# A change to a kernel

A Trainium2 kernel in raw Bass. Each change is traced through the code before it is run; then its result is given, and at the end why.

## The inputs

From the reference program:

~~~python
kernel_name = 'mk_xattn_ffn_d2_seqx_r8_28faa9'
~~~

The reference program's inputs, by name, type and shape:

~~~text
x: float32 [4, 512, 128]
ctx_1024: float32 [4, 77, 128]
mask_BxSxS2_ik0: int32 [4, 512, 77]
L0_xattn_fm_w: float32 [8, 8]
L0_xattn_fm_b: float32 [8]
L0_xattn_fc_w: float32 [128, 256]
L0_xattn_fc_b: float32 [128]
L0_ffn_gate_W: float32 [128, 8]
L0_ffn_W1: float32 [8, 128, 64]
L0_ffn_b1: float32 [8, 64]
L0_ffn_W2: float32 [8, 64, 128]
L0_ffn_b2: float32 [8, 128]
L0_ffn_Ws1: float32 [128, 64]
L0_ffn_bs1: float32 [64]
L0_ffn_Ws2: float32 [64, 128]
L0_ffn_bs2: float32 [128]
L0_ffn_route_scale: float32 []
L1_xattn_Wq: float32 [128, 128]
L1_xattn_bq: float32 [128]
L1_xattn_Wk: float32 [128, 128]
L1_xattn_bk: float32 [128]
L1_xattn_Wv: float32 [128, 128]
L1_xattn_bv: float32 [128]
L1_xattn_Wo: float32 [128, 128]
L1_xattn_bo: float32 [128]
L1_ffn_gate_w: float32 [8, 128]
L1_ffn_gate_up_w: float32 [8, 1024, 128]
L1_ffn_down_w: float32 [8, 128, 512]
~~~

## The kernel

This version passes the check below. Parts that the changes do not touch are left out, as marked.

~~~python
from contextlib import ExitStack
import concourse.bass as bass
from concourse import mybir
F32 = mybir.dt.float32
F32R = mybir.dt.float32r
BF16 = mybir.dt.bfloat16
I32 = mybir.dt.int32
ALU = mybir.AluOpType
ACT = mybir.ActivationFunctionType
AX = mybir.AxisListType
P = 128
NB, SEQ, D = 4, 512, 128
NI = SEQ // P
KEYS = 77
HEADS, HD, FD = 16, 8, 16
HH = HEADS // 2
HK = HH * KEYS
NC = -(-HK // P)
E0, H0 = 8, 64
E1, F1 = 8, 512
WR = 3
NT = NB * NI
CH = 2
ROWS = NT * P
NBLK = CH * NT + E1 - 1
EPS = 1e-5
BIG = 3.0e38
SCALE = float(D) ** -0.5
NJ = 2 * NC
LAG = 2
RING = 5
STEPS = NB * NJ + LAG
UNITS = 2 * NI
UNIT = HH * (FD + 1)
AV_BANKS = (3, 6, 7)
UNIT_GROUPS = ((0, 3), (3, 4), (4, 6), (6, 8))
EARLY = 2
HOT_DVE = 27
VAL_DVE = 8
XR = 4
UNROLL = 8
PACK = 6
LOOP0 = 4
LOOP1 = LOOP0 + (NBLK - 1 - LOOP0) // UNROLL * UNROLL
def max_banks(b, j):
    return 6 if b == 0 and j % 2 else 4
def chunks_of_step(m):
    c = m - LAG
    if not 0 < c < NB * NJ or c % NJ == 0:
        return []
    return [c - 1, c] if c % NJ == 1 else [c]
def chunk_rows(c):
    return min(P, HK - c * P)
def chunk_heads(c):
    first = c * P // KEYS
    last = (c * P + chunk_rows(c) - 1) // KEYS
    return first, last + 1
def two_layer_kernel(nc, A, out):
    with ExitStack() as ctx:
        def sem(name):
            return ctx.enter_context(nc.semaphore(name))
        def sb(name, shape, dt=F32, at=ctx):
            return at.enter_context(nc.sbuf_tensor(name, shape, dt))
        ps = ctx.enter_context(nc.psum_tensor("ps", [P, 8, 512], F32))
        bank = [ps[:, i, :] for i in range(8)]
# ... lines 66 to 111 left out
        KT = sb("KT", [P, NB * KEYS], at=l0)
        VT = sb("VT", [P, NB * KEYS], at=l0)
# ... lines 114 to 141 left out
        on = sb("on", [P, NI, HEADS * FD], at=l0)
        onT = sb("onT", [P, NI, 2, P], at=l0)
        l0.close()
        mlp = ExitStack()
        hraw = sb("hraw", [P, 2, SEQ], at=mlp)
        hg = sb("hg", [P, 2, 4, SEQ], at=mlp)
        hs = sb("hs", [H0, 2, SEQ], at=mlp)
        gT3 = sb("gT3", [3 * E0, NB, SEQ], BF16, at=mlp)
        mlp.close()
        r_hot = sb("r_hot", [P, CH * NT, P], BF16)
        b_val = sb("b_val", [P, CH * NT, 2, NBLK], BF16)
        slots = ExitStack()
        b_hot = sb("b_hot", [P, CH * NT, NBLK], BF16, at=slots)
        slots.close()
        gl = sb("gl", [P, 2, F1])
        hh = sb("hh", [P, 2, F1])
        hhT = sb("hhT", [P, 2, 4, P])
        xg = sb("xg", [P, XR, D])
        xghi = sb("xghi", [P, 2, P], F32R)
        xglo = sb("xglo", [P, 2, P], F32R)
        yb = sb("yb", [P, 2, D])
        sc = sb("sc", [P, 2, NI, KEYS])
        scm = sb("scm", [P, 2, NI])
        pr = sb("pr", [P, NB, NI, KEYS])
        prT = sb("prT", [KEYS, 2, SEQ])
        srec = sb("srec", [P, 2, NI])
        upn = sb("upn", [P, WR, 2 * F1])
        uphi = sb("uphi", [P, E1 * 2 * F1], F32R)
        uplo = sb("uplo", [P, E1 * 2 * F1], F32R)
        dnT = sb("dnT", [P, E1 * F1])
        onehot = sb("onehot", [P, CH, NT, E1])
        wgt = sb("wgt", [P, CH, NT])
        cnt = sb("cnt", [P, NT + 1, E1], BF16)
        lower = sb("lower", [P, P], BF16)
        onesb = sb("onesb", [P, P], BF16)
        before = sb("before", [P, E1, E1])
        iota_n = sb("iota_n", [P, E1, NT])
        iota_k = sb("iota_k", [P, NBLK])
        iota_r = sb("iota_r", [P, P], BF16)
        tile_q = sb("tile_q", [P, CH * NT], BF16)
        p_one = sb("p_one", [P, 1])
# ... lines 183 to 194 left out
        m_k = sc[0:1, :, :, :].rearrange("p s i k -> p (s i k)")[:, 0:NBLK * E1].rearrange("p (k e) -> p k e", e=E1)
        m_kf = sb("m_kf", [1, NBLK])
        blk_e = sb("blk_e", [1, NBLK], I32)
        m_pack = sb("m_pack", [1, NBLK])
        blk_es = sb("blk_es", [1, NBLK + PACK], I32)
        inv = sb("inv", [P, 2, NBLK])
        row_f = sb("row_f", [P, 3, NBLK])
        src_row = sb("src_row", [P, NBLK], I32)
        dst_row = sb("dst_row", [P, NBLK], I32)
        yc = dnT[:, :].rearrange("p (b c i d) -> p b c i d", b=NB, c=CH, i=NI)
        xn_dram = nc.dram_tensor("xn_dram", (ROWS, D), F32, kind="Internal").ap()
        y_dram = nc.dram_tensor("y_dram", (CH * ROWS + NBLK * P, D), F32, kind="Internal").ap()
        XT2 = (0, 1, 7, 1)
        XT3 = (5, 5, 5, 1)
        def load_sem(name):
            return sem("ld_" + name)
        ld_x = [load_sem(f"x{b}") for b in range(NB)]
        ld_ctx, ld_fm, ld_w, ld_small, ld_mask = (load_sem(n) for n in ("ctx", "fm", "w", "small", "mask"))
        ld_up = [load_sem(f"up{e}") for e in range(E1)]
        ld_dn = [load_sem(f"dn{e}") for e in range(E1)]
        stored = sem("stored")
        pool_ident, pool_const, pool_mask, pool_ind, pool_kb = (sem("pool_" + n) for n in ("ident", "const", "mask", "ind", "kb"))
        pool_kbf = sem("pool_kbf")
        pool_xb, pool_rstd = sem("pool_xb"), sem("pool_rstd")
        dve_c, dve_link = sem("dve_c"), sem("dve_link")
        pe_ctxT, pe_fm, pe_kz, pe_kv, pe_ak, pe_vt = (sem("pe_" + n) for n in ("ctxT", "fm", "kz", "kv", "ak", "vt"))
        dve_ctxT, dve_fmT, dve_Wz, dve_kf, dve_kb = (sem("dve_" + n) for n in ("ctxT", "fmT", "Wz", "kf", "kb"))
        act_kv, act_ak = (sem("act_" + n) for n in ("kv", "ak"))
        act_kf, act_vx = sem("act_kf"), sem("act_vx")
        dve_mv, dve_xn, pe_xT, xT_ready = sem("dve_mv"), sem("dve_xn"), sem("pe_xT"), sem("act_xT")
        dve_route = sem("dve_route")
        pe_z, act_qhi, act_q, dve_q = sem("pe_z"), sem("act_qhi"), sem("act_q"), sem("dve_q")
        pe_max, dve_max, dve_nm, pe_nmT, act_nmT = (sem(n) for n in ("pe_max", "dve_max", "dve_nm", "pe_nmT", "act_nmT"))
        pe_sc, act_ex, pe_av, dve_on, pe_onT, act_onT, pe_fc = (
            sem(n) for n in ("pe_sc", "act_ex", "pe_av", "dve_on", "pe_onT", "act_onT", "pe_fc"))
        dve_x = sem("dve_x")
        pe_lg, act_lg, dve_g, pe_gT, dve_gT, pe_G, pe_h, act_h, dve_hg, pe_y = (
            sem(n) for n in ("pe_lg", "act_lg", "dve_g", "pe_gT", "dve_gT", "pe_G", "pe_h", "act_h", "dve_hg", "pe_y"))
        pe_s1, dve_s1, act_s1, pe_pT, act_pT, pe_o1 = (sem(n) for n in ("pe_s1", "dve_s1", "act_s1", "pe_pT", "act_pT", "pe_o1"))
        act_uphi, dve_uplo = sem("act_uphi"), sem("dve_uplo")
        dve_cnt, pe_rank, dve_hot, pe_inv, dve_idx = (sem(n) for n in ("dve_cnt", "pe_rank", "dve_hot", "pe_inv", "dve_idx"))
        pe_xg, dve_xg, pe_up, act_gl, dve_h, pe_hT, act_hT, pe_y1, dve_y1 = (
            sem(n) for n in ("pe_xg", "dve_xg", "pe_up", "act_gl", "dve_h", "pe_hT", "act_hT", "pe_y1", "dve_y1"))
        dve_posf, dve_bhot, dve_rhot, pool_rhot = (sem(n) for n in ("dve_posf", "dve_bhot", "dve_rhot", "pool_rhot"))
        dve_bval, act_bval, pool_bval = (sem(n) for n in ("dve_bval", "act_bval", "pool_bval"))
        xn_stored = sem("xn_stored")
        gathered = [sem(f"gathered{r}") for r in range(XR)]
        scattered = [sem("scattered0"), sem("scattered1")]
        y_loaded = [sem(f"y_loaded{b}") for b in range(NB)]
        act_y, dve_y, dve_out, pool_out = sem("act_y"), sem("dve_y"), sem("dve_out"), sem("pool_out")
        x_dram = A["x"].rearrange("b (i p) d -> b p i d", p=P)
        out_dram = out.rearrange("b (i p) d -> b p i d", p=P)
        mask_dram = A["mask_BxSxS2_ik0"].rearrange("b (i p) k -> b p i k", p=P)
        def row(name):
            return A[name].rearrange("(a n) -> a n", a=1)
        def col(name):
            return A[name].rearrange("(n a) -> n a", a=1)
        def everywhere(name, n=P):
            return A[name].partition_broadcast(n)
        block = ctx.enter_context(nc.Block())
        N_SMALL = 14
        N_FM = 2
        N_W = 9
        @block.sync
        def _(sp):
            sp.dma_start(ctx_tok[:, :, :], A["ctx_1024"].rearrange("b k d -> k b d")).then_inc(ld_ctx, 16)
            sp.dma_start(fm[:, 0:HD], A["L0_xattn_fm_w"]).then_inc(ld_fm, 16)
            sp.dma_start(fm[:, HD:HD + 1], col("L0_xattn_fm_b")).then_inc(ld_fm, 16)
# ... lines 263 to 278 left out
            sp.dma_start(b1[:, :], A["L0_ffn_b1"].rearrange("(c a) h -> (a h) c", a=2),
                         allow_slow_non_contiguous=True).then_inc(ld_small, 16)
            sp.dma_start(bs1[:, :], col("L0_ffn_bs1")).then_inc(ld_small, 16)
            for t in range(3):
                sp.dma_start(b2[E0 * t:E0 * t + E0, :], A["L0_ffn_b2"]).then_inc(ld_small, 16)
            sp.dma_start(route_scale[:, :], A["L0_ffn_route_scale"].partition_broadcast(P)).then_inc(ld_small, 16)
            for b in range(NB):
                sp.dma_start(mask_i[:, b, :].rearrange("p (i k) -> p i k", i=NI), mask_dram[b]).then_inc(ld_mask, 16)
            sp.wait_ge(pe_fc, NB)
            sp.wait_ge(dve_on, len(UNIT_GROUPS) * NB)
            sp.wait_ge(act_onT, NB * NI)
            sp.wait_ge(pool_mask, 3)
            for e in range(E1):
                if e >= WR:
                    sp.wait_ge(dve_uplo, 2 * (e - WR + 1))
                sp.dma_start(upn[:, e % WR, :], A["L1_ffn_gate_up_w"][:, e, :]).then_inc(ld_up[e], 16)
                sp.dma_start(dnT[:, e * F1:(e + 1) * F1], A["L1_ffn_down_w"][:, e, :]).then_inc(ld_dn[e], 16)
            for b in range(NB):
                sp.wait_ge(dve_xn, (3 * NB + b + 1) * NI)
                sp.dma_start(xn_dram[b * SEQ:(b + 1) * SEQ, :].rearrange("(i p) d -> p i d", p=P), xn[:, b, :, :]).then_inc(xn_stored, 16)
            for s in range(2):
                sp.wait_ge(scattered[s], 16 * ((NBLK - s + 1) // 2))
            for b in range(NB):
                for c in range(CH):
                    sp.dma_start(yc[:, b, c, :, :],
                                 y_dram[c * ROWS + b * SEQ:c * ROWS + (b + 1) * SEQ, :].rearrange("(i p) d -> p i d", p=P))\
                        .then_inc(y_loaded[b], 16)
            for b in range(NB):
                if b < NB - 1:
                    sp.wait_ge(pool_out, b + 1)
                else:
                    sp.wait_ge(dve_out, 1)
                sp.dma_start(out_dram[b], x[:, b, :, :]).then_inc(stored, 16)
            sp.wait_ge(stored, 16 * NB)
        def wide(ap, *shape):
            return ap.to_broadcast(list(shape))
        @block.gpsimd
        def _(g):
            link = [0]
            def ordered(ins):
                link[0] += 1
                ins.then_inc(pool_const, 1)
                g.wait_ge(pool_const, link[0])
            def band(t, pattern, mult, width, base=0):
                ordered(g.affine_select(out=t, in_=t, compare_op=ALU.is_ge, fill=0.0, base=base,
                                        pattern=pattern, channel_multiplier=mult))
                ordered(g.affine_select(out=t, in_=t, compare_op=ALU.is_ge, fill=0.0, base=width - 1 - base,
                                        pattern=[[-s, n] for s, n in pattern], channel_multiplier=-mult))
            def layernorm_rstd(k):
                for b in range(NB):
                    g.wait_ge(dve_mv, k * NB + b + 1)
                    ordered(g.tensor_scalar(rstd[:, b, :], mv[:, b, :, 1], EPS, None, ALU.add))
                    g.tensor_tensor(rstd[:, b, :], rstd[:, b, :], neghalf[:, :], ALU.pow).then_inc(pool_rstd, 1)
            def add_bias(k):
                for b in range(NB):
                    if k == 0:
                        g.wait_ge(ld_x[b], 16)
                        g.wait_ge(ld_small, 16 * N_SMALL)
                    else:
                        g.wait_ge(dve_x, (k - 1) * NB + b + 1)
                    g.tensor_tensor(xb[:, b, :, :], x[:, b, :, :], wide(biases[:, k:k + 1, :], P, NI, D), ALU.add)\
                        .then_inc(pool_xb, 1)
# ... lines 341 to 348 left out
            band(isgn[:, :, 0, :], [[0, HH], [-1, HD]], 1, 1)
            g.tensor_scalar(isgn[:, :, 1, :], isgn[:, :, 0, :], -1.0, None, ALU.mult).then_inc(pool_mask, 1)
            g.tensor_scalar(mask16[:, 1, :], mask16[:, 0, :], -1.0, None, ALU.mult).then_inc(pool_mask, 1)
            ordered(g.memset(neghalf[:, :], -0.5))
            layernorm_rstd(0)
# ... lines 354 to 374 left out
            ordered(g.iota(iota8[:, :, :], pattern=[[0, NT], [-1, E0]], base=E0, channel_multiplier=0,
                           allow_small_or_imprecise_dtypes=True))
            for part in range(3):
                ordered(g.memset(selGt[:, part, :], 1.0))
# ... lines 379 to 399 left out
            layernorm_rstd(3)
            def const(t, value=None, **iota):
                if value is not None:
                    ordered(g.memset(t, value))
                else:
                    ordered(g.iota(t, allow_small_or_imprecise_dtypes=True, **iota))
            const(lower[:, :], 1.0)
            ordered(g.affine_select(out=lower[:, :], in_=lower[:, :], compare_op=ALU.is_gt, fill=0.0, base=0,
                                    pattern=[[1, P]], channel_multiplier=-1))
            const(onesb[:, :], 1.0)
            const(cnt[:, NT, :], 0.0)
            const(before[:, :, :], 1.0)
            ordered(g.affine_select(out=before[:, :, :], in_=before[:, :, :], compare_op=ALU.is_gt, fill=0.0, base=0,
                                    pattern=[[1, E1], [-1, E1]], channel_multiplier=0))
            const(iota_n[:, :, :], pattern=[[0, E1], [P, NT]], base=0, channel_multiplier=0)
            const(iota_k[:, :], pattern=[[1, NBLK]], base=0, channel_multiplier=0)
            const(iota_r[:, :], pattern=[[1, P]], base=0, channel_multiplier=0)
            const(tile_q[:, :], pattern=[[1, CH * NT]], base=0, channel_multiplier=0)
            const(p_one[:, :], pattern=[[0, 1]], base=1, channel_multiplier=1)
            g.iota(pad_row[:, :], pattern=[[P, NBLK]], base=CH * ROWS + 1, channel_multiplier=1,
                   allow_small_or_imprecise_dtypes=True).then_inc(pool_mask, 1)
            def gather(k):
                if k >= XR:
                    g.wait_ge(pe_xg, k - XR + 1)
                g.indirect_dma_start(xg[:, k % XR, :], None, xn_dram,
                                     bass.IndirectOffsetOnAxis(ap=src_row[:, k:k + 1], axis=0)).then_inc(gathered[k % XR], 16)
            def scatter(k):
                g.wait_ge(dve_y1, k + 1)
                g.indirect_dma_start(y_dram, bass.IndirectOffsetOnAxis(ap=dst_row[:, k:k + 1], axis=0),
                                     yb[:, k % 2, :], None).then_inc(scattered[k % 2], 16)
            g.wait_ge(dve_posf, 1)
            for n in range(HOT_DVE, CH * NT):
                if n == HOT_DVE + 2:
                    g.wait_ge(dve_bhot, 1)
                    g.tensor_tensor(b_val[:, VAL_DVE:, 0, :], b_hot[:, VAL_DVE:, :],
                                    wide(tile_q[:, VAL_DVE:].unsqueeze(2), P, CH * NT - VAL_DVE, NBLK), ALU.mult).then_inc(pool_bval, 1)
                g.tensor_scalar(r_hot[:, n, :], iota_r[:, :], m_posf[:, 0, n:n + 1], None, ALU.is_equal).then_inc(pool_rhot, 1)
            g.wait_ge(dve_idx, 1)
            g.wait_ge(xn_stored, 16 * NB)
            for k in range(NBLK):
                gather(k)
                if k >= XR + 2:
                    scatter(k - XR - 2)
            for k in range(NBLK - XR - 2, NBLK):
                scatter(k)
            for b in range(NB - 1):
                g.wait_ge(dve_y, (b + 1) * NI)
                g.wait_ge(act_y, (b + 1) * NI)
                g.tensor_tensor(x[:, b, :, :], x[:, b, :, :], yc[:, b, 1, :, :], ALU.add).then_inc(pool_out, 1)
        @block.vector
        def _(v):
            link = [0]
            routed = [0]
            def step(ins):
                if routed[0]:
                    routed[0] += 1
                    ins.then_inc(dve_route, 1)
                else:
                    link[0] += 1
                    ins.then_inc(dve_link, 1)
            def settle():
                if routed[0] > 1:
                    v.wait_ge(dve_route, routed[0] - 1)
                else:
                    v.wait_ge(dve_link, link[0])
            def layernorm_stats(b):
                for i in range(NI):
                    step(v.bn_stats(stats[:, b, i, :], x[:, b, i, :]))
                settle()
                for i in range(NI):
                    ins = v.bn_aggr(mv[:, b, i, :], stats[:, b, i, :])
                    if i < NI - 1:
                        step(ins)
                settle()
                ins.then_inc(dve_mv, 1)
            def layernorm_apply(k, b):
                v.wait_ge(pool_rstd, k * NB + b + 1)
                for i in range(NI):
                    v.tensor_scalar(xn[:, b, i, :], x[:, b, i, :], mv[:, b, i, 0:1], rstd[:, b, i:i + 1],
                                    ALU.subtract, ALU.mult).then_inc(dve_xn, 1)
            def first_best(t0, t1, src, best, onehot_):
                t, n = slice(t0, t1), t1 - t0
                def w(i):
                    return wide(r_m[:, i, t].unsqueeze(2), P, n, E0)
# ... lines 484 to 493 left out
            def second_best(t0, t1):
                t = slice(t0, t1)
                step(v.scalar_tensor_tensor(out=r_a[:, t, :], in0=r_o1[:, t, :], scalar=-BIG, in1=r_s[:, t, :],
                                            op0=ALU.mult, op1=ALU.add))
                settle()
                first_best(t0, t1, r_a, 2, r_o2)
            def best_weights(t0, t1):
                m, t = r_m, slice(t0, t1)
                step(v.tensor_tensor(m[:, 4, t], m[:, 0, t], m[:, 2, t], ALU.add))
                settle()
                step(v.reciprocal(m[:, 5, t], m[:, 4, t]))
                settle()
                step(v.tensor_tensor(m[:, 0, t], m[:, 0, t], m[:, 5, t], ALU.mult))
                step(v.tensor_tensor(m[:, 2, t], m[:, 2, t], m[:, 5, t], ALU.mult))
                settle()
# ... lines 509 to 546 left out
            def max_of(b, j):
                i, half = divmod(j, 2)
                pair = max_banks(b, j)
                v.wait_ge(pe_max, b * 2 * NI + j + 1)
                v.tensor_reduce(mx[:, b % 2, i, half * HH:half * HH + HH].rearrange("p (a h) -> p a h", a=2),
                                ps[:, pair:pair + 2, 0:HK // 2].rearrange("p a (h k) -> p a h k", h=HH // 2),
                                AX.X, ALU.max).then_inc(dve_max, 1)
            def negate_max(b):
# ... lines 555 to 557 left out
                m, r = mx[:, b % 2], nmr[:, b % 2]
                step(v.tensor_scalar(nm[:, b % 2, :, 0, :], m, -1.0, None, ALU.mult))
                settle()
                step(v.scalar_tensor_tensor(out=r, in0=m, scalar=-1.0, in1=nm[:, b % 2, :, 0, :], op0=ALU.mult, op1=ALU.subtract))
# ... lines 562 to 578 left out
            def gate_scores(part, t0, t1):
                t = slice(t0, t1)
                v.wait_ge(act_lg, part + 1)
                step(v.tensor_scalar(r_s[:, t, :], r_s[:, t, :], 1.0, None, ALU.add))
                settle()
                step(v.reciprocal(r_s[:, t, :], r_s[:, t, :]))
                settle()
                step(v.tensor_scalar(r_s[:, t, :], r_s[:, t, :], route_scale[:, 0:1], None, ALU.mult))
                settle()
            def gate_parts(t0, t1):
                t, n = slice(t0, t1), t1 - t0
                step(v.tensor_tensor(r_o1[:, t, :], r_o1[:, t, :], wide(r_m[:, 0, t].unsqueeze(2), P, n, E0), ALU.mult))
                step(v.tensor_tensor(r_o2[:, t, :], r_o2[:, t, :], wide(r_m[:, 2, t].unsqueeze(2), P, n, E0), ALU.mult))
# ... lines 592 to 601 left out
            def attention_out(b):
                v.wait_ge(pe_fc, b + 1)
                v.wait_ge(pool_xb, b + 1)
                v.tensor_tensor(x[:, b, :, :].rearrange("p i d -> p (i d)"), bank[0],
                                xb[:, b, :, :].rearrange("p i d -> p (i d)"), ALU.add).then_inc(dve_x, 1)
                v.wait_ge(dve_x, b + 1)
                layernorm_stats(b)
# ... lines 609 to 636 left out
            def copy_gates(b):
                v.wait_ge(pe_gT, b + 1)
                v.tensor_copy(gT3[:, b, :], bank[7].bitcast(BF16)[0:3 * E0, 0:SEQ]).then_inc(dve_gT, 1)
# ... lines 640 to 683 left out
            def low_weights(e):
                for c in range(2):
                    n = 2 * e + c
                    cols = slice(n * SEQ, (n + 1) * SEQ)
                    v.wait_ge(act_uphi, n + 1)
                    v.tensor_tensor(uplo[:, cols], upn[:, e % WR, c * SEQ:(c + 1) * SEQ], uphi[:, cols].bitcast(F32),
                                    ALU.subtract).then_inc(dve_uplo, 1)
# ... lines 691 to 758 left out
            settle()
            step(v.tensor_scalar(m_posi[:, 1, :], m_posi[:, 0, :], P - 1, None, ALU.bitwise_and))
            step(v.tensor_scalar(m_posi[:, 2, :], m_posi[:, 0, :], 7, None, ALU.logical_shift_right))
            settle()
            v.tensor_copy(m_posf[:, :, :], m_posi[:, 1:3, :]).then_inc(dve_posf, 1)
# ... lines 764 to 769 left out
            for n in range(HOT_DVE):
                v.tensor_scalar(r_hot[:, n, :], iota_r[:, :], m_posf[:, 0, n:n + 1], None, ALU.is_equal).then_inc(dve_rhot, 1)
            v.wait_ge(pe_inv, 1)
            step(v.tensor_copy(inv[:, :, :], bank[7][:, 0:2 * NBLK].rearrange("p (a k) -> p a k", a=2)))
            settle()
            q, u, row, t0, t1 = inv[:, 0, :], inv[:, 1, :], row_f[:, 0, :], row_f[:, 1, :], row_f[:, 2, :]
            step(v.scalar_tensor_tensor(out=row, in0=q, scalar=float(P), in1=u, op0=ALU.mult, op1=ALU.add))
            step(v.tensor_scalar(t0, q, float(NT), -float(ROWS), ALU.is_ge, ALU.mult))
            step(v.scalar_tensor_tensor(out=t1, in0=u, scalar=0.0, in1=pad_row[:, :], op0=ALU.is_equal, op1=ALU.mult))
            settle()
            step(v.scalar_tensor_tensor(out=t0, in0=row, scalar=-1.0, in1=t0, op0=ALU.add, op1=ALU.add))
            step(v.scalar_tensor_tensor(out=t1, in0=row, scalar=-1.0, in1=t1, op0=ALU.add, op1=ALU.add))
            settle()
            step(v.tensor_scalar(src_row[:, :], t0, 0.0, None, ALU.max))
            settle()
            v.tensor_copy(dst_row[:, :], t1).then_inc(dve_idx, 1)
            step(v.tensor_tensor(m_k[:, :, :], wide(m_ce[0:1, :].unsqueeze(1), 1, NBLK, E1),
                                 wide(iota_k[0:1, :].unsqueeze(2), 1, NBLK, E1), ALU.is_le))
            settle()
            step(v.tensor_reduce(m_kf[:, :], m_k[:, :, :], AX.X, ALU.add))
            settle()
            step(v.tensor_scalar(m_kf[:, :], m_kf[:, :], float(E1 - 1), None, ALU.min))
            settle()
            step(v.tensor_copy(blk_e[:, :], m_kf[:, :]))
            end = NBLK - PACK + 3
            body = slice(LOOP0, end)
            step(v.tensor_copy(m_pack[:, body], m_kf[:, LOOP0 - 2:end - 2]))
            for j in range(1, PACK):
                settle()
                step(v.scalar_tensor_tensor(out=m_pack[:, body], in0=m_kf[:, LOOP0 - 2 + j:end - 2 + j],
                                            scalar=float(E1 ** j), in1=m_pack[:, body], op0=ALU.mult, op1=ALU.add))
            settle()
            v.tensor_copy(blk_es[:, body], m_pack[:, body]).then_inc(dve_hot, 1)
            def split_xg(k, s):
                v.wait_ge(pe_xg, k + 1)
                v.tensor_copy(xghi[:, s, :], bank[7][:, 0:P]).then_inc(dve_xg, 1)
                v.wait_ge(dve_xg, 2 * k + 1)
                v.tensor_tensor(xglo[:, s, :], bank[7][:, 0:P], xghi[:, s, :].bitcast(F32), ALU.subtract).then_inc(dve_xg, 1)
            def gate_up(k, s, first=False):
                v.wait_ge(act_gl, k + 1)
                if not first:
                    v.wait_ge(pe_hT, k - 1)
                v.tensor_tensor(hh[:, s, :], gl[:, s, :], bank[2 + s], ALU.mult).then_inc(dve_h, 1)
            def copy_y(k, s, first=False):
                v.wait_ge(pe_y1, k + 1)
                if not first:
                    v.wait_ge(scattered[s], 8 * k - 8 * s)
                v.tensor_copy(yb[:, s, :], bank[6][:, 0:D]).then_inc(dve_y1, 1)
            def block_step(k, s, first=False):
                split_xg(k + 1, 1 - s)
                copy_y(k - 2, s, first)
                gate_up(k, s)
            split_xg(0, 0)
            for k in range(2):
                split_xg(k + 1, 1 - k)
                gate_up(k, k, first=True)
            for k in range(2, LOOP0):
                block_step(k, k % 2, first=True)
            with v.Fori(LOOP0, LOOP1, UNROLL) as k0:
                for j in range(UNROLL):
                    block_step(k0 + j, j % 2)
            for k in range(LOOP1, NBLK - 1):
                block_step(k, k % 2)
            gate_up(NBLK - 1, (NBLK - 1) % 2)
            for k in range(NBLK - 3, NBLK):
                copy_y(k, k % 2)
            for b in range(NB):
                v.wait_ge(y_loaded[b], 32)
                for i in range(NI):
                    v.scalar_tensor_tensor(out=x[:, b, i, :], in0=yc[:, b, 0, i, :], scalar=wgt[:, 0, b * NI + i:b * NI + i + 1],
                                           in1=x[:, b, i, :], op0=ALU.mult, op1=ALU.add).then_inc(dve_y, 1)
            b = NB - 1
            v.wait_ge(dve_y, NB * NI)
            v.wait_ge(act_y, NB * NI)
            v.tensor_tensor(x[:, b, :, :], x[:, b, :, :], yc[:, b, 1, :, :], ALU.add).then_inc(dve_out, 1)
        @block.scalar
        def _(s):
            def copy_xT(k, b, src):
                s.wait_ge(pe_xT, k * NB + b + 1)
                s.activation(xnT[:, b, :], src, ACT.Copy).then_inc(xT_ready, 1)
            for half in range(2):
                s.wait_ge(pe_kz, half + 1)
                s.wait_ge(dve_fmT, 1)
                s.activation(kf[:, half, :], bank[2 + half][:, 0:NB * KEYS], ACT.Exp, bias=fmT[:, HD:HD + 1]).then_inc(act_kf, 1)
            copy_xT(0, 0, bank[4])
            for b in range(NB):
# ... lines 856 to 885 left out
            def copy_nmT(b):
                s.wait_ge(pe_nmT, b + 1)
                s.activation(nmT[:, b % 2, :], bank[0].bitcast(BF16)[0:3 * HEADS, 0:SEQ], ACT.Copy).then_inc(act_nmT, 1)
            def copy_onT(b, pair):
                s.wait_ge(pe_onT, b * NI + 2 * pair + 2)
                s.activation(onT[:, 2 * pair:2 * pair + 2, :, :].rearrange("p i a t -> p (i a t)"),
                             bank[0], ACT.Copy).then_inc(act_onT, 2)
            def gate_exp(part, t0, t1):
                s.wait_ge(pe_lg, part + 1)
                s.activation(r_s[:, t0:t1, :], bank[0][:, t0 * E0:t1 * E0].rearrange("p (i e) -> p i e", i=t1 - t0),
                             ACT.Exp, scale=-1.0).then_inc(act_lg, 1)
# ... lines 897 to 933 left out
            def copy_weights(e):
                s.wait_ge(ld_up[e], 16)
                for c in range(2):
                    cols = slice((2 * e + c) * SEQ, (2 * e + c + 1) * SEQ)
                    s.activation(uphi[:, cols], upn[:, e % WR, c * SEQ:(c + 1) * SEQ], ACT.Copy).then_inc(act_uphi, 1)
            def softmax_exp(b):
                s.wait_ge(dve_s1, b + 1)
                s.activation(pr[:, b], sc[:, b % 2], ACT.Exp, scale=-SCALE).then_inc(act_s1, 1)
# ... lines 942 to 949 left out
            def copy_probs(b):
                s.wait_ge(pe_pT, b + 1)
                if b >= 2:
                    s.wait_ge(pe_o1, b - 1)
                s.activation(prT[:, b % 2, :], bank[1][0:KEYS, :], ACT.Copy).then_inc(act_pT, 1)
# ... lines 955 to 967 left out
            s.activation(b_val[:, :, 1, :], b_hot[:, :, :], ACT.Copy, scale=p_one[:, 0:1]).then_inc(act_bval, 1)
            def gelu(k, s_, first=False):
                s.wait_ge(pe_up, k + 1)
                if not first:
                    s.wait_ge(dve_h, k - 1)
                s.activation(gl[:, s_, :], bank[s_], ACT.Gelu).then_inc(act_gl, 1)
            def copy_hT(k, s_, first=False):
                s.wait_ge(pe_hT, k + 1)
                if not first:
                    s.wait_ge(pe_y1, k - 1)
                s.activation(hhT[:, s_, :, :].rearrange("p c t -> p (c t)"), bank[4], ACT.Copy).then_inc(act_hT, 1)
            gelu(0, 0, first=True)
            for k in range(1, LOOP0):
                gelu(k, k % 2, first=k < 2)
                copy_hT(k - 1, (k - 1) % 2, first=k < 3)
            with s.Fori(LOOP0, LOOP1, UNROLL) as k0:
                for j in range(UNROLL):
                    gelu(k0 + j, j % 2)
                    copy_hT(k0 + j - 1, 1 - j % 2)
            for k in range(LOOP1, NBLK):
                gelu(k, k % 2)
                copy_hT(k - 1, (k - 1) % 2)
# ... lines 990 to 997 left out
        def _(pe):
            def mm(out_, lhsT, rhs, start=True, stop=True):
                return pe.matmul(out_, lhsT, rhs, start=start, stop=stop, skip_group_check=True)
            def transpose_xn(k, b, dst):
                for i in range(NI):
                    pe.wait_ge(dve_xn, (k * NB + b) * NI + i + 1)
                    ins = pe.transpose(dst[:, i * P:(i + 1) * P], xn[:, b, i, :], ident[:, :])
                ins.then_inc(pe_xT, 1)
# ... lines 1006 to 1063 left out
            def turn_nm(b):
                pe.wait_ge(dve_nm, b + 1)
                if b >= 2:
                    pe.wait_ge(dve_x, b - 1)
                for i in range(NI):
                    ins = pe.transpose(bank[0].bitcast(BF16)[0:3 * HEADS, i * P:(i + 1) * P],
                                       nm[:, b % 2, i].rearrange("p a h -> p (a h)"), identb[:, :])
                ins.then_inc(pe_nmT, 1)
            def score_job(m):
                b, j = divmod(m, NJ)
                half, c = divmod(j, NC)
                rows = chunk_rows(c)
                cols = slice(c * P, c * P + rows)
                o = bank[1 + m % 2][0:rows, :]
                if j == 0:
                    pe.wait_ge(act_nmT, b + 1)
                if m >= 2:
                    pe.wait_ge(act_ex, m - 1)
                mm(o, sel[:, half, cols], nmT[:, b % 2, :], True, False)
                mm(o, kbhi[:, b, half, cols], qhi[:, b, half, :], False, False)
                mm(o, kblo[:, b, half, cols], qhi[:, b, half, :], False, False)
                mm(o, kbhi[:, b, half, cols], qlo[:, b, half, :], False, True).then_inc(pe_sc, 1)
            def gate_logits(b, last):
                pe.wait_ge(ld_small, 16 * N_SMALL)
                pe.wait_ge(xT_ready, NB + b + 1)
                for i in range(NI):
                    at = (b * NI + i) * E0
                    ins = mm(bank[0][:, at:at + E0], xnT[:, b, i * P:(i + 1) * P], gate0[:, :])
                if last:
                    ins.then_inc(pe_lg, 1)
            def turn_on(b, pair):
# ... lines 1095 to 1108 left out
            def project(b):
                pe.wait_ge(act_onT, (b + 1) * NI)
                for i in range(NI):
                    for a in range(2):
                        ins = mm(bank[0][:, i * D:(i + 1) * D], onT[:, i, a, :], fcT[:, a, :], a == 0, a == 1)
                ins.then_inc(pe_fc, 1)
            def value_job(n):
# ... lines 1116 to 1120 left out
                for i in range(NI):
# ... lines 1122 to 1125 left out
                    ins = mm(bank[AV_BANKS[u // 3]][:, at:at + (h1 - h0) * (FD + 1)],
                             ex[0:rows, n % RING, i * P:(i + 1) * P],
                             Vx[0:rows, 2 * b + half, c, h0:h1, :].rearrange("r h f -> r (h f)"),
                             start=c == 0 and u in (0, 3, 6), stop=False)
                ins.then_inc(pe_av, 1)
            pe.wait_ge(act_ak, 3)
# ... lines 1132 to 1149 left out
            for m in range(STEPS):
# ... lines 1151 to 1161 left out
                if 2 <= b < NB and j == 2:
                    gate_logits(b - 2, True)
                if 1 <= b < NB and j in (3, 4):
                    turn_on(b - 1, j - 3)
# ... lines 1166 to 1169 left out
            def turn_gates(b):
                pe.wait_ge(dve_g, min(b, EARLY) + 1)
                if b == 0:
                    pe.wait_ge(dve_on, len(UNIT_GROUPS) * NB)
                else:
                    pe.wait_ge(dve_gT, b)
                for i in range(NI):
                    ins = pe.transpose(bank[7].bitcast(BF16)[0:3 * E0, i * P:(i + 1) * P],
                                       g3[:, b * NI + i].rearrange("p a e -> p (a e)"), identb[:, :])
                ins.then_inc(pe_gT, 1)
            def hidden(b, c):
                n = 5 * b + c
                if n >= 2:
                    pe.wait_ge(act_h, n - 1)
                if c < 4:
                    mm(bank[1 + n % 2], W1[:, c * P:(c + 1) * P], xnT[:, b, :]).then_inc(pe_h, 1)
                else:
                    mm(bank[1 + n % 2][0:H0, :], Ws1[:, :], xnT[:, b, :]).then_inc(pe_h, 1)
            def spread_gates(b, c):
                m = 4 * b + c
                if c == 0:
                    pe.wait_ge(dve_gT, b + 1)
                if m >= 2:
                    pe.wait_ge(dve_hg, m - 1)
                mm(bank[3 + m % 2], selG[:, c, :], gT3[:, b, :]).then_inc(pe_G, 1)
            pe.wait_ge(pool_mask, 3)
            pe.wait_ge(act_ex, NB * NJ)
            for b in range(NB + 1):
# ... lines 1198 to 1220 left out
                if b >= 1:
# ... lines 1222 to 1226 left out
                    for i in range(NI):
                        o = bank[5 + p % 2][:, i * D:(i + 1) * D]
                        tok = slice(i * P, (i + 1) * P)
                        for c in range(4):
                            mm(o, hg[:, p % 2, c, tok], W2[:, c, :], c == 0, False)
                        mm(o, hs[:, p % 2, tok], Ws2[:, :], False, False)
                        for t in range(3):
                            ins = mm(o, gT3[:, p, tok], b2s[:, t, :], False, t == 2)
                    ins.then_inc(pe_y, 1)
            def warm(n):
                for _ in range(n):
                    mm(bank[3], identb[:, :], wide(identb[:, :].unsqueeze(1), P, 4, P))
            def scores1(b):
                warm(3)
                pe.wait_ge(xT_ready, 2 * NB + b + 1)
                if b >= 2:
                    pe.wait_ge(dve_s1, b - 1)
                for i in range(NI):
                    o = bank[4 + b % 2][:, i * KEYS:(i + 1) * KEYS]
                    ins = mm(o, xnT[:, b, i * P:(i + 1) * P], keyA[:, b * KEYS:(b + 1) * KEYS])
                ins.then_inc(pe_s1, 1)
            def turn_probs(b):
                warm(3)
                pe.wait_ge(act_s1, b + 1)
                if b >= 1:
                    pe.wait_ge(act_pT, b)
                else:
                    pe.wait_ge(xT_ready, 3 * NB)
                for i in range(NI):
                    ins = pe.transpose(bank[1][0:KEYS, i * P:(i + 1) * P], pr[:, b, i, :], ident[:, :])
                ins.then_inc(pe_pT, 1)
            def values1(b):
                warm(3)
                pe.wait_ge(act_pT, b + 1)
                pe.wait_ge(dve_x, 2 * NB + b)
                for t in range(NI):
                    pair, i = divmod(t, 2)
                    ins = mm(bank[6 + pair][:, i * (D + 1):(i + 1) * (D + 1)],
                             prT[:, b % 2, t * P:(t + 1) * P], Vo[:, b, :])
                ins.then_inc(pe_o1, 1)
            def turn_xn3(b):
                warm(3)
                if b == 0:
                    pe.wait_ge(dve_s1, NB)
                elif b < NB - 1:
                    pe.wait_ge(xT_ready, 3 * NB + b)
                else:
                    pe.wait_ge(act_pT, NB)
                transpose_xn(3, b, bank[XT3[b]])
            def expert_logits(b):
                warm(3)
                pe.wait_ge(xT_ready, 3 * NB + b + 1)
                for i in range(NI):
                    at = (b * NI + i) * E1
                    ins = mm(bank[4][:, at:at + E1], xnT[:, b, i * P:(i + 1) * P], gate1[:, :])
                if b == NB - 1:
                    ins.then_inc(pe_lg, 1)
# ... lines 1284 to 1309 left out
            rank = bank[6][:, 0:(NT + 1) * E1]
            mm(rank, lower[:, :], cnt[:, :, :].rearrange("p t e -> p (t e)"), True, False)
            for t in range(NT):
                left = NT - t
                ins = mm(rank[:, (t + 1) * E1:].rearrange("p (t e) -> p t e", e=E1), onesb[:, :],
                         wide(cnt[:, t:t + 1, :], P, left, E1), False, t == NT - 1)
            ins.then_inc(pe_rank, 1)
            for n in range(20, 32, 2):
# ... lines 1318 to 1337 left out
            warm(12)
            def turn_xg(k, r, first=False):
                pe.wait_ge(gathered[r], (k - r) * (16 // XR) + 16)
                if not first:
                    pe.wait_ge(dve_xg, 2 * k)
                pe.transpose(bank[7][:, 0:P], xg[:, r, :], ident[:, :]).then_inc(pe_xg, 1)
            def experts(k):
                packed = pe.value_load(blk_es[0:1, bass.ds(k, 1)], min_val=0, max_val=E1 ** PACK - 1)
                return [((packed // E1 ** j) % E1) * F1 for j in range(PACK)]
            def up(k, s, e, first=False):
                pe.wait_ge(dve_xg, 2 * k + 2)
                if not first:
                    pe.wait_ge(dve_h, k - 1)
                for a in range(2):
                    o = bank[2 * a + s]
                    cols = bass.ds(e * 2 + a * F1, F1)
                    mm(o, xghi[:, s, :], uphi[:, cols], True, False)
                    mm(o, xghi[:, s, :], uplo[:, cols], False, False)
                    ins = mm(o, xglo[:, s, :], uphi[:, cols], False, True)
                ins.then_inc(pe_up, 1)
            def turn_h(k, s, first=False):
                pe.wait_ge(dve_h, k + 1)
                if not first:
                    pe.wait_ge(act_hT, k)
                for c in range(4):
                    ins = pe.transpose(bank[4][:, c * P:(c + 1) * P], hh[:, s, c * P:(c + 1) * P], ident[:, :])
                ins.then_inc(pe_hT, 1)
            def down(k, s, e, first=False):
                pe.wait_ge(act_hT, k + 1)
                if not first:
                    pe.wait_ge(dve_y1, k)
                for c in range(4):
                    ins = mm(bank[6][:, 0:D], hhT[:, s, c, :], dnT[:, bass.ds(e + c * P, P)], c == 0, c == 3)
                ins.then_inc(pe_y1, 1)
            def block_step(k, j, e, e2, first=False):
                s = j % 2
                up(k, s, e)
                turn_xg(k + 1, (j + 1) % XR)
                down(k - 2, s, e2, first)
                turn_h(k - 1, 1 - s)
            pe.wait_ge(dve_uplo, 2 * E1)
            for e in range(E1):
                pe.wait_ge(ld_dn[e], 16)
            turn_xg(0, 0, first=True)
            turn_xg(1, 1)
            pe.wait_ge(dve_hot, 1)
            e = [pe.value_load(blk_e[0:1, 0:1], min_val=0, max_val=E1 - 1) * F1]
            up(0, 0, e[0], first=True)
            turn_xg(2, 2)
            e.append(pe.value_load(blk_e[0:1, 1:2], min_val=0, max_val=E1 - 1) * F1)
            up(1, 1, e[1], first=True)
            turn_h(0, 0, first=True)
            e += experts(LOOP0)
            for k in range(2, LOOP0):
                block_step(k, k, e[k], e[k - 2], first=k == 2)
            with pe.Fori(LOOP0, LOOP1, UNROLL) as k0:
                e = []
                for j in range(UNROLL + 2):
                    if j % PACK == 0:
                        columns = experts(k0 + j)
                    e.append(pe.snap(columns[j % PACK]))
                    if j >= 2:
                        block_step(k0 + j - 2, LOOP0 + j - 2, e[j], e[j - 2])
            last = NBLK - 1
            e = experts(last - PACK + 3)
            for k in range(LOOP1, last):
                block_step(k, k, e[k - last - 1], e[k - last - 3])
            up(last, last % 2, e[-1])
            turn_h(last - 1, 1 - last % 2)
            down(last - 2, last % 2, e[-3])
            turn_h(last, last % 2)
            down(last - 1, 1 - last % 2, e[-2])
            down(last, last % 2, e[-1])
_INS = ["x", "ctx_1024", "mask_BxSxS2_ik0", "L0_xattn_fm_w", "L0_xattn_fm_b", "L0_xattn_fc_w", "L0_xattn_fc_b",
        "L0_ffn_gate_W", "L0_ffn_W1", "L0_ffn_b1", "L0_ffn_W2", "L0_ffn_b2", "L0_ffn_Ws1", "L0_ffn_bs1", "L0_ffn_Ws2",
        "L0_ffn_bs2", "L0_ffn_route_scale", "L1_xattn_Wq", "L1_xattn_bq", "L1_xattn_Wk", "L1_xattn_bk", "L1_xattn_Wv",
        "L1_xattn_bv", "L1_xattn_Wo", "L1_xattn_bo", "L1_ffn_gate_w", "L1_ffn_gate_up_w", "L1_ffn_down_w"]
_TURNED = ("L1_xattn_Wk", "L1_xattn_Wv", "L1_xattn_Wo", "L1_ffn_gate_w")
def kernel(**inputs):
    import numpy as _np
    import concourse.bacc as _bacc
    from concourse import mybir as _mybir
    from concourse.bass_utils import run_bass_kernel_spmd as _run
    nc = _bacc.Bacc("TRN2", target_bir_lowering=False, num_devices=1)
    arrays, aps = {}, {}
    for name in _INS:
        a = _np.asarray(inputs[name])
        if name in _TURNED:
            a = a.T
        elif name == "L0_xattn_fc_w":
            a = a.T.reshape(2, P, D).transpose(1, 0, 2)
        elif name == "L1_ffn_gate_up_w":
            a = a.transpose(2, 0, 1)
        elif name == "L1_ffn_down_w":
            a = a.reshape(E1, D, 4, P).transpose(3, 0, 2, 1).reshape(P, E1, F1)
        a = _np.ascontiguousarray(a)
        if a.ndim == 0:
            a = a.reshape(1)
        arrays[f"in_{name}_dram"] = a
        aps[name] = nc.dram_tensor(f"in_{name}_dram", a.shape, _mybir.dt.from_np(a.dtype), kind="ExternalInput").ap()
    out = nc.dram_tensor("out_0_dram", (NB, SEQ, D), F32, kind="ExternalOutput").ap()
# ... lines 1439 to 1442 left out
~~~

## The check

Each version is built for the chip and then run in the instruction-level simulator with its race detector on. The run must end, and the outputs must be finite and agree with the reference within bounds. A version can fail by a data race, a semaphore race, a deadlock, NaN or inf, wrong values, a read of memory that it has not written, or a refusal by the build. The simulator fills memory that was never written with NaN and refuses most reads of bytes that still belong to an earlier tile.

## Change 1, to the kernel above

~~~diff
--- before.py
+++ after.py
@@ -38,10 +38,12 @@
 HOT_DVE = 27
 VAL_DVE = 8
 XR = 4
+YR = 4
+BACK = 3
 UNROLL = 8
 PACK = 6
-LOOP0 = 4
-LOOP1 = LOOP0 + (NBLK - 1 - LOOP0) // UNROLL * UNROLL
+LOOP0 = 8
+LOOP1 = LOOP0 + (NBLK - 2 - LOOP0) // UNROLL * UNROLL
 def max_banks(b, j):
     return 6 if b == 0 and j % 2 else 4
 def chunks_of_step(m):
@@ -159,7 +161,7 @@
         xg = sb("xg", [P, XR, D])
         xghi = sb("xghi", [P, 2, P], F32R)
         xglo = sb("xglo", [P, 2, P], F32R)
-        yb = sb("yb", [P, 2, D])
+        yb = sb("yb", [P, YR, D])
         sc = sb("sc", [P, 2, NI, KEYS])
         scm = sb("scm", [P, 2, NI])
         pr = sb("pr", [P, NB, NI, KEYS])
@@ -239,7 +241,7 @@
         dve_bval, act_bval, pool_bval = (sem(n) for n in ("dve_bval", "act_bval", "pool_bval"))
         xn_stored = sem("xn_stored")
         gathered = [sem(f"gathered{r}") for r in range(XR)]
-        scattered = [sem("scattered0"), sem("scattered1")]
+        scattered = [sem(f"scattered{r}") for r in range(YR)]
         y_loaded = [sem(f"y_loaded{b}") for b in range(NB)]
         act_y, dve_y, dve_out, pool_out = sem("act_y"), sem("dve_y"), sem("dve_out"), sem("pool_out")
         x_dram = A["x"].rearrange("b (i p) d -> b p i d", p=P)
@@ -296,8 +298,8 @@
             for b in range(NB):
                 sp.wait_ge(dve_xn, (3 * NB + b + 1) * NI)
                 sp.dma_start(xn_dram[b * SEQ:(b + 1) * SEQ, :].rearrange("(i p) d -> p i d", p=P), xn[:, b, :, :]).then_inc(xn_stored, 16)
-            for s in range(2):
-                sp.wait_ge(scattered[s], 16 * ((NBLK - s + 1) // 2))
+            for s in range(YR):
+                sp.wait_ge(scattered[s], 16 * ((NBLK - s + YR - 1) // YR))
             for b in range(NB):
                 for c in range(CH):
                     sp.dma_start(yc[:, b, c, :, :],
@@ -426,7 +428,7 @@
             def scatter(k):
                 g.wait_ge(dve_y1, k + 1)
                 g.indirect_dma_start(y_dram, bass.IndirectOffsetOnAxis(ap=dst_row[:, k:k + 1], axis=0),
-                                     yb[:, k % 2, :], None).then_inc(scattered[k % 2], 16)
+                                     yb[:, k % YR, :], None).then_inc(scattered[k % YR], 16)
             g.wait_ge(dve_posf, 1)
             for n in range(HOT_DVE, CH * NT):
                 if n == HOT_DVE + 2:
@@ -438,9 +440,9 @@
             g.wait_ge(xn_stored, 16 * NB)
             for k in range(NBLK):
                 gather(k)
-                if k >= XR + 2:
-                    scatter(k - XR - 2)
-            for k in range(NBLK - XR - 2, NBLK):
+                if k >= XR + 4:
+                    scatter(k - XR - 4)
+            for k in range(NBLK - XR - 4, NBLK):
                 scatter(k)
             for b in range(NB - 1):
                 g.wait_ge(dve_y, (b + 1) * NI)
@@ -791,12 +793,12 @@
             step(v.tensor_scalar(m_kf[:, :], m_kf[:, :], float(E1 - 1), None, ALU.min))
             settle()
             step(v.tensor_copy(blk_e[:, :], m_kf[:, :]))
-            end = NBLK - PACK + 3
-            body = slice(LOOP0, end)
-            step(v.tensor_copy(m_pack[:, body], m_kf[:, LOOP0 - 2:end - 2]))
+            end = NBLK - PACK + BACK + 1
+            body = slice(2 * BACK, end)
+            step(v.tensor_copy(m_pack[:, body], m_kf[:, BACK:end - BACK]))
             for j in range(1, PACK):
                 settle()
-                step(v.scalar_tensor_tensor(out=m_pack[:, body], in0=m_kf[:, LOOP0 - 2 + j:end - 2 + j],
+                step(v.scalar_tensor_tensor(out=m_pack[:, body], in0=m_kf[:, BACK + j:end - BACK + j],
                                             scalar=float(E1 ** j), in1=m_pack[:, body], op0=ALU.mult, op1=ALU.add))
             settle()
             v.tensor_copy(blk_es[:, body], m_pack[:, body]).then_inc(dve_hot, 1)
@@ -810,29 +812,32 @@
                 if not first:
                     v.wait_ge(pe_hT, k - 1)
                 v.tensor_tensor(hh[:, s, :], gl[:, s, :], bank[2 + s], ALU.mult).then_inc(dve_h, 1)
-            def copy_y(k, s, first=False):
+            def copy_y(k, r, first=False):
                 v.wait_ge(pe_y1, k + 1)
                 if not first:
-                    v.wait_ge(scattered[s], 8 * k - 8 * s)
-                v.tensor_copy(yb[:, s, :], bank[6][:, 0:D]).then_inc(dve_y1, 1)
-            def block_step(k, s, first=False):
-                split_xg(k + 1, 1 - s)
-                copy_y(k - 2, s, first)
-                gate_up(k, s)
-            split_xg(0, 0)
+                    v.wait_ge(scattered[r], (k - r) * (16 // YR))
+                v.tensor_copy(yb[:, r, :], bank[5 + r % 2][:, 0:D]).then_inc(dve_y1, 1)
+            def block_step(k, j, first=False):
+                split_xg(k + 2, j % 2)
+                gate_up(k, j % 2)
+                copy_y(k - BACK, (j - BACK) % YR, first)
             for k in range(2):
-                split_xg(k + 1, 1 - k)
-                gate_up(k, k, first=True)
-            for k in range(2, LOOP0):
-                block_step(k, k % 2, first=True)
+                split_xg(k, k)
+            for k in range(BACK):
+                split_xg(k + 2, k % 2)
+                gate_up(k, k % 2, first=k < 2)
+            for k in range(BACK, LOOP0):
+                block_step(k, k, first=k < BACK + YR)
             with v.Fori(LOOP0, LOOP1, UNROLL) as k0:
                 for j in range(UNROLL):
-                    block_step(k0 + j, j % 2)
-            for k in range(LOOP1, NBLK - 1):
-                block_step(k, k % 2)
-            gate_up(NBLK - 1, (NBLK - 1) % 2)
-            for k in range(NBLK - 3, NBLK):
-                copy_y(k, k % 2)
+                    block_step(k0 + j, j)
+            for k in range(LOOP1, NBLK):
+                if k + 2 < NBLK:
+                    split_xg(k + 2, k % 2)
+                gate_up(k, k % 2)
+                copy_y(k - BACK, (k - BACK) % YR)
+            for k in range(NBLK - BACK, NBLK):
+                copy_y(k, k % YR)
             for b in range(NB):
                 v.wait_ge(y_loaded[b], 32)
                 for i in range(NI):
@@ -1362,52 +1367,54 @@
                 for c in range(4):
                     ins = pe.transpose(bank[4][:, c * P:(c + 1) * P], hh[:, s, c * P:(c + 1) * P], ident[:, :])
                 ins.then_inc(pe_hT, 1)
-            def down(k, s, e, first=False):
+            def down(k, j, e, first=False):
                 pe.wait_ge(act_hT, k + 1)
                 if not first:
-                    pe.wait_ge(dve_y1, k)
+                    pe.wait_ge(dve_y1, k - 1)
                 for c in range(4):
-                    ins = mm(bank[6][:, 0:D], hhT[:, s, c, :], dnT[:, bass.ds(e + c * P, P)], c == 0, c == 3)
+                    ins = mm(bank[5 + j % 2][:, 0:D], hhT[:, j % 2, c, :], dnT[:, bass.ds(e + c * P, P)], c == 0, c == 3)
                 ins.then_inc(pe_y1, 1)
-            def block_step(k, j, e, e2, first=False):
-                s = j % 2
-                up(k, s, e)
-                turn_xg(k + 1, (j + 1) % XR)
-                down(k - 2, s, e2, first)
-                turn_h(k - 1, 1 - s)
+            def block_step(k, j, e, e3, first=False):
+                up(k, j % 2, e)
+                turn_xg(k + 2, (j + 2) % XR)
+                down(k - BACK, j - BACK, e3, first)
+                turn_h(k - 1, (j - 1) % 2)
             pe.wait_ge(dve_uplo, 2 * E1)
             for e in range(E1):
                 pe.wait_ge(ld_dn[e], 16)
             turn_xg(0, 0, first=True)
             turn_xg(1, 1)
             pe.wait_ge(dve_hot, 1)
-            e = [pe.value_load(blk_e[0:1, 0:1], min_val=0, max_val=E1 - 1) * F1]
-            up(0, 0, e[0], first=True)
-            turn_xg(2, 2)
-            e.append(pe.value_load(blk_e[0:1, 1:2], min_val=0, max_val=E1 - 1) * F1)
-            up(1, 1, e[1], first=True)
-            turn_h(0, 0, first=True)
-            e += experts(LOOP0)
-            for k in range(2, LOOP0):
-                block_step(k, k, e[k], e[k - 2], first=k == 2)
+            e = []
+            for k in range(BACK):
+                e.append(pe.value_load(blk_e[0:1, k:k + 1], min_val=0, max_val=E1 - 1) * F1)
+                up(k, k % 2, e[k], first=k < 2)
+                turn_xg(k + 2, (k + 2) % XR)
+                if k >= 1:
+                    turn_h(k - 1, (k - 1) % 2, first=k < 2)
+            e += experts(2 * BACK)
+            for k in range(BACK, LOOP0):
+                block_step(k, k, e[k], e[k - BACK], first=k < BACK + 2)
             with pe.Fori(LOOP0, LOOP1, UNROLL) as k0:
                 e = []
-                for j in range(UNROLL + 2):
+                for j in range(UNROLL + BACK):
                     if j % PACK == 0:
                         columns = experts(k0 + j)
                     e.append(pe.snap(columns[j % PACK]))
-                    if j >= 2:
-                        block_step(k0 + j - 2, LOOP0 + j - 2, e[j], e[j - 2])
+                    if j >= BACK:
+                        block_step(k0 + j - BACK, UNROLL + j - BACK, e[j], e[j - BACK])
             last = NBLK - 1
-            e = experts(last - PACK + 3)
-            for k in range(LOOP1, last):
-                block_step(k, k, e[k - last - 1], e[k - last - 3])
-            up(last, last % 2, e[-1])
-            turn_h(last - 1, 1 - last % 2)
-            down(last - 2, last % 2, e[-3])
+            rest = NBLK - PACK + BACK
+            e = experts(LOOP1)[0:rest - LOOP1] + experts(rest)
+            for k in range(LOOP1, NBLK):
+                up(k, k % 2, e[k - LOOP1 + BACK])
+                if k + 2 < NBLK:
+                    turn_xg(k + 2, (k + 2) % XR)
+                down(k - BACK, k - BACK, e[k - LOOP1])
+                turn_h(k - 1, (k - 1) % 2)
             turn_h(last, last % 2)
-            down(last - 1, 1 - last % 2, e[-2])
-            down(last, last % 2, e[-1])
+            for k in range(NBLK - BACK, NBLK):
+                down(k, k, e[k - LOOP1 + BACK])
 _INS = ["x", "ctx_1024", "mask_BxSxS2_ik0", "L0_xattn_fm_w", "L0_xattn_fm_b", "L0_xattn_fc_w", "L0_xattn_fc_b",
         "L0_ffn_gate_W", "L0_ffn_W1", "L0_ffn_b1", "L0_ffn_W2", "L0_ffn_b2", "L0_ffn_Ws1", "L0_ffn_bs1", "L0_ffn_Ws2",
         "L0_ffn_bs2", "L0_ffn_route_scale", "L1_xattn_Wq", "L1_xattn_bq", "L1_xattn_Wk", "L1_xattn_bk", "L1_xattn_Wv",
~~~

### Trace

1. The diff, hunk by hunk.
   - Constants: adds `YR = 4`, `BACK = 3`; `LOOP0` 4→8; `LOOP1` formula changes.
   - `yb` goes from 2 to 4 slots; `scattered` from 2 to 4 semaphores.
   - SP waits on four `scattered` totals.
   - `scatter` uses slot and semaphore `k % YR`; its lag behind `gather` goes from 6 to 8.
   - Packing of `m_pack`/`blk_es` starts at 6, with offset 3.
   - DVE: `split_xg` runs two blocks ahead, `copy_y` three behind, on banks 5 and 6; order within a step changes.
   - PE: `down` three behind on banks 5/6, `turn_xg` two ahead; expert lists, prologue and tail are rewritten.

2. Constants. `NBLK` = 32+7 = 39. `LOOP1` = 8 + 29//8*8 = 32, so trips start at 8, 16, 24 and the tail is 32..38. ACT keeps its text: `range(1, LOOP0)` covers 1..7, the loop 8..31, its tail 32..38. Both loop starts are multiples of 8, so `j % 2` and `(j+2) % XR` match the block number.

3. Space. `yb` grows 1024 B per partition; the full total cannot be formed. Does the shift move a later tensor under a live older one? The `mlp` overlay is 4096+16384+4096+4096 = 28672 B. From the same base, `r_hot` 8192, `b_val` 4992, `gl`, `hh`, `hhT` 4096 each, `xg` 2048, `xghi` and `xglo` 1024 each reach 29568. So `yb` and all that moves lie above `mlp`. `b_hot` (2496 B) lies under `gl` only, which is unmoved. Against the `l0` overlay, the `upn`/`dnT` loads wait for `pe_fc`, `dve_on` and `act_onT` totals, and the other moved tensors seen being written belong to layer 1. No new conflict shows.

4. Packing. `end` = 39-6+3+1 = 37; `body` = 6..36, 31 elements; `in0` for j=0 is `m_kf[3:34]`, also 31, and for j=5 is 8:39, in range. Entry k holds blocks k-3..k+2. The maximum is 8^6-1 = 262143, exact in fp32. PE loads entries 6; 8, 14; 16, 22; 24, 30; 32, 36. All are written before `dve_hot`, and `blk_e` is covered by the intervening `settle()`.

5. Expert lists. Prologue: three loads plus `experts(6)` = blocks 0..8; uses reach `e[7]`. Loop: `e[j]` is block k0-3+j; `up(k0+j-3)` takes `e[j]` and `down` takes `e[j-3]`, block k-3. Correct for k0=8 and 24. Tail: `rest` = 36; `experts(32)[0:4]` is 29..32 and `experts(36)` is 33..38. k=32 uses `e[3]`=32 and `e[0]`=29; k=38 uses `e[9]`=38; the final `down(36..38)` uses `e[7..9]`. All match. Eleven snaps replace ten per trip; register room cannot be settled from these lines.

6. `xghi`/`xglo`: can `split_xg(k+2)` overwrite the slot that `up(k)` reads? It now comes before `gate_up(k)`, so DVE has not seen `pe_up` for block k. It does wait `pe_xg >= k+3`, set by `turn_xg(k+2)`, which PE issues after `up(k)`, including its last `xglo` matmul. The Trainium skill's TensorE page states that matmuls start and complete in program order, and a transpose is a matmul. `pe_xg` therefore implies `up(k)` is finished. Closed for k=0 (slot 0, `pe_xg` 3), 8 and 36.

7. Bank 7. `turn_xg(k+2)` waits `dve_xg >= 2k+4`, both splits of k+1 done. The first two blocks: `turn_xg(1)` waits 2, `turn_xg(2)` waits 4. Closed. `gathered`: block 4 waits (4-0)*4+16 = 32 on slot 0; `gather(4)` starts only after `pe_xg >= 1`, so one DMA is in flight per semaphore.

8. Banks 5 and 6. `down(k)` waits `dve_y1 >= k-1`, so `copy_y(k-2)`, the previous reader of that bank, is done; blocks 0 and 1 skip it by `first=k < 5`, and `down(2)` waits 1. `copy_y` picks `5 + r % 2` with r = k%4, the same parity. Does an older user of bank 5 remain? `scores1` and `turn_xn3` used it: `turn_xn3(0)` waits `dve_s1 >= NB`, and `expert_logits` waits `xT_ready` for each copy out, on PE before the block steps. For the left-out PE lines 1284–1309 and 1318–1337, nothing printed puts any other bank 5 write there.

9. `hhT`. `copy_hT(k-1)` waits `pe_y1 >= k-2`, exactly `down(k-3)`, the last reader of that slot, and PE issues that before `turn_h(k-1)`. `down(k-3)` needs `act_hT >= k-2`, satisfied two ACT steps earlier. `hh`: `gate_up(2)` waits `pe_hT >= 1`. `up(2)` waits `dve_h >= 1`, freeing banks 0 and 2.

10. `yb`. `copy_y(4)` at k=7 waits `scattered[0] >= 16`; `copy_y(8)` waits 32; blocks 0..3 skip by `k < 7`. In the loop j=0, `(0-3) % 4` = 1 and block 5 has slot 1. `scatter(8)` follows `copy_y(8)`, which saw 32, so two scatters never share a semaphore in flight. The SP totals are 10, 10, 10, 9 times 16, matching 39 blocks.

11. Deadlock. PE step k needs DVE results from step k-1 or earlier: `split_xg(k+1)`, `gate_up(k-1)`, `copy_y(k-5)`. DVE step k needs PE step k's `turn_xg(k+2)`, `up(k)` through gelu, and `down(k-3)`; none of these waits on DVE step k. Could Pool close a cycle? `gather(k)` comes after `scatter(k-9)`, needing `copy_y` at DVE step k-6, while its row is used at PE step k-2. `copy_y(k)` needs `scatter(k-4)`, behind `gather(k+4)`, which waits `pe_xg >= k+1`, reached at PE step k-2. No cycle.

12. Tail. DVE splits 34..38, copies 29..35, then 36..38; PE turns 34..38, runs `down` 29..35, then `turn_h(38)` and 36..38. Counts agree. ACT's last `copy_hT(38)` lies in left-out lines and is needed by both versions.

13. Weighing: no fault found. The riskiest new access is `split_xg(k+2)` over `up(k)`'s operands; `v.wait_ge(pe_xg, k + 1)`, called with k+2, closes it through PE completion order. Remaining doubt lies in registers, the unseen space total and left-out bank use. The forecast is a pass.

Verdict before the run: it passes the check (chance of passing: 88 in 100).

### Result

The version passed the check. It also gave the right result on a Trainium2 chip.

## Why change 1 passed

A near version failed with a semaphore race:

~~~text
SemaphoreRace: PE (I-4201) waits for semaphore $213 gathered0 >= 40, which can be met part-way through Pool (I-404) (incremented it to 48): on hardware the wait may pass before all of it has landed.
~~~

From that version to this one (the hunks that bear on the fault; 4 others are left out):

~~~diff
--- before.py
+++ after.py
@@ -1377,8 +1375,8 @@
                     ins = mm(bank[5 + j % 2][:, 0:D], hhT[:, j % 2, c, :], dnT[:, bass.ds(e + c * P, P)], c == 0, c == 3)
                 ins.then_inc(pe_y1, 1)
-            def block_step(k, j, e, e3):
+            def block_step(k, j, e, e3, first=False):
                 up(k, j % 2, e)
                 turn_xg(k + 2, (j + 2) % XR)
-                down(k - BACK, j - BACK, e3, first=j < BACK + 2)
+                down(k - BACK, j - BACK, e3, first)
                 turn_h(k - 1, (j - 1) % 2)
             pe.wait_ge(dve_uplo, 2 * E1)
@@ -1404,16 +1403,17 @@
                     e.append(pe.snap(columns[j % PACK]))
                     if j >= BACK:
-                        block_step(k0 + j - BACK, LOOP0 + BACK + j, e[j], e[j - BACK])
+                        block_step(k0 + j - BACK, UNROLL + j - BACK, e[j], e[j - BACK])
             last = NBLK - 1
-            e = experts(last - PACK + BACK + 1)
+            rest = NBLK - PACK + BACK
+            e = experts(LOOP1)[0:rest - LOOP1] + experts(rest)
             for k in range(LOOP1, NBLK):
-                up(k, k % 2, e[k - last - 1])
+                up(k, k % 2, e[k - LOOP1 + BACK])
                 if k + 2 < NBLK:
                     turn_xg(k + 2, (k + 2) % XR)
-                down(k - BACK, k - BACK, e[k - BACK - last - 1])
+                down(k - BACK, k - BACK, e[k - LOOP1])
                 turn_h(k - 1, (k - 1) % 2)
             turn_h(last, last % 2)
             for k in range(NBLK - BACK, NBLK):
-                down(k, k, e[k - last - 1])
+                down(k, k, e[k - LOOP1 + BACK])
 _INS = ["x", "ctx_1024", "mask_BxSxS2_ik0", "L0_xattn_fm_w", "L0_xattn_fm_b", "L0_xattn_fc_w", "L0_xattn_fc_b",
         "L0_ffn_gate_W", "L0_ffn_W1", "L0_ffn_b1", "L0_ffn_W2", "L0_ffn_b2", "L0_ffn_Ws1", "L0_ffn_bs1", "L0_ffn_Ws2",
~~~

The easiest place to break was the slot argument inside PE's hardware loop, where the block number is a register and the slot a Python constant. `turn_xg(k + 2, (j + 2) % XR)` is right only if `j` equals the block number modulo 4. The passing call `block_step(k0 + j - BACK, UNROLL + j - BACK, e[j], e[j - BACK])` passes 8..15 for blocks 8..15. Block 10 gets slot 2 and waits for (10-2)*4+16 = 48, the full total of gathers 2, 6 and 10.

The near version passed `LOOP0 + BACK + j`; its `LOOP0` line is not printed, and 4, the value that fits the message's 40, is taken here (the offset of 6 holds on the first trip for any `LOOP0`). Its first trip, j = 3, gave 10 for block 4, off by 6: parity survived, modulo 4 did not. `turn_xg(6, 0)` then waited on `gathered[0]` for (6-0)*4+16 = 40. Gathers 0, 4 and 8 bring that semaphore to 16, 32 and 48, so 40 falls inside gather 8, as the message says. The message gives values but not the block; gather 8 follows from the count.

The deciding rule, from the message and the Trainium skill's DMA page, is that only a DMA's full 16 shows that all its data landed. A chip run of the near version would also transpose slot 0 in place of slot 2 (not run).

The trace in hindsight. Step 2 decided it: both loop starts are multiples of 8, so "`j % 2` and `(j+2) % XR` match the block number". Step 7 computed the wait only for block 4, 32 on slot 0; the first loop trip gives 48 on slot 2, equally whole. Step 8's bank 5 claim and step 12's last `copy_hT(38)` rested on left-out lines. The result settles those two doubts for this kernel, and the register and space doubts of steps 5 and 3.

To carry over. When a rotating DMA slot is picked by a Python index inside a loop over a register, check that index against the block number modulo the ring size, not just its parity, and that each wait is a whole multiple of 16.
